# A change to a kernel

A Trainium2 kernel in raw Bass. Each change is traced through the code before it is run; then its result is given, and at the end why.

## The inputs

From the reference program:

~~~python
kernel_name = 'mk_decoder_postln_d2_seqx_r8_b21ea7'
~~~

The reference program's inputs, by name, type and shape:

~~~text
x: float32 [8, 128, 128]
ctx_1024: float32 [8, 128, 128]
fside_BxSxS2_0: float32 [8, 128, 128]
mask_BxSxS2_ik1: int32 [8, 128, 128]
L0_attn_Wq: float32 [128, 128]
L0_attn_bq: float32 [128]
L0_attn_Wk: float32 [128, 128]
L0_attn_bk: float32 [128]
L0_attn_Wv: float32 [128, 128]
L0_attn_bv: float32 [128]
L0_attn_Wo: float32 [128, 128]
L0_attn_bo: float32 [128]
L0_xattn_wq_k: float32 [128, 128]
L0_xattn_wq_b: float32 [128]
L0_xattn_wk_k: float32 [128, 128]
L0_xattn_wk_b: float32 [128]
L0_xattn_wv_k: float32 [128, 128]
L0_xattn_wv_b: float32 [128]
L0_xattn_wo_k: float32 [128, 128]
L0_xattn_wo_b: float32 [128]
L0_ffn_base_w: float32 [128, 128]
L0_ffn_base_b: float32 [128]
L0_ffn_lora_A: float32 [8, 128, 16]
L0_ffn_lora_B: float32 [8, 16, 128]
L0_ffn_router_w: float32 [8, 128]
L0_ffn_router_b: float32 [8]
L1_attn_W1: float32 [128, 128]
L1_attn_bias1: float32 [128]
L1_attn_W2: float32 [128, 128]
L1_attn_bias2: float32 [128]
L1_attn_memory_weights: float32 [41, 128]
L1_xattn_W_Q: float32 [16, 128, 8]
L1_xattn_W_K: float32 [16, 128, 8]
L1_xattn_W_V: float32 [16, 128, 8]
L1_xattn_g_w: float32 [128, 128]
L1_xattn_g_b: float32 [128]
L1_xattn_out_w: float32 [128, 128]
L1_xattn_out_b: float32 [128]
L1_ffn_w1_w: float32 [512, 128]
L1_ffn_w1_s: float32 [512]
L1_ffn_w2_w: float32 [512, 128]
L1_ffn_w2_s: float32 [512]
L1_ffn_h1_w: float32 [512, 512]
L1_ffn_h1_s: float32 [512]
L1_ffn_h2_w: float32 [512, 512]
L1_ffn_h2_s: float32 [512]
L1_ffn_w3_w: float32 [128, 512]
L1_ffn_w3_s: float32 [128]
~~~

## The kernel

This version passes the check below. Parts that the changes do not touch are left out, as marked.

~~~python
from contextlib import ExitStack
import math
import concourse.bass as bass
from concourse import mybir
from concourse.alu_op_type import AluOpType as ALU
F32 = mybir.dt.float32
BF16 = mybir.dt.bfloat16
I32 = mybir.dt.int32
ACT = mybir.ActivationFunctionType
AX = mybir.AxisListType
B, S, D = 8, 128, 128
H, DH = 16, 8
PAIRS = B // 2
HG = 4
COLG = 32
GROUPS = H // HG
UNITS = 2 * GROUPS
E_, R_ = 8, 16
TAPS = 40
POOL_TAPS = 10
PRODUCTS = 3
CHUNKS = 4
HID = 512
KT = HID // 128
EPS = 1e-5
SCALE = 1.0 / math.sqrt(DH)
MASK_DIAG, MASK_HI, MASK_LO = 64000.0, 15616.0, 9.0
A0, A1, RET = 0, 1, 2
CORE_STEPS = 3 * PAIRS
COLS = dict(bq0=0, bk0=1, bq1=2, bk1=3, bias1=4, gb=5, s1=6, s2=10, sh1=14, sh2=18, mw=22)
NCOLS = 22 + TAPS + 1
ROWS = dict(bv0=0, bo0=1, bv1=2, bo1=3, base_b=4, bias2=5, out_b=6, s3=7)
STEPS = [(A0, 0), (A0, 1), (A0, 2), (A1, 0), (A0, 3), (A1, 1), (A1, 2), (A1, 3), (RET, 0), (RET, 1), (RET, 2), (RET, 3)]
STEP_OF = {cp: k for k, cp in enumerate(STEPS)}
SOFTMAX_UNITS = 2 * PAIRS * UNITS
assert all((core == RET) == (k >= 2 * PAIRS) for k, (core, j) in enumerate(STEPS))
def unit(u):
    core, j = STEPS[u // UNITS]
    e, g = (u // GROUPS) % 2, u % GROUPS
    return core, 2 * j + e, g, e
def head_of(g, i):
    return HG * i + g
def seq_no(core, b):
    return 2 * STEP_OF[core, b // 2] + b % 2
def make_schedule():
    at = {}
    def put(step, slot, *items):
        while slot >= UNITS:
            step, slot = step + 1, slot - UNITS
        at.setdefault((step, slot), []).extend(items)
    for k, (core, j) in enumerate(STEPS):
# ... lines 52 to 75 left out
        put(k, 15, ("gate", j))
        put(k, 17, ("experts", j))
        put(k, 18, ("rstd", 2, j))
        put(k, 19, ("apply", 2, j))
        put(k, 20, ("xT", 2, j))
        put(k, 21, ("projP", j))
        for c in range(CHUNKS):
            put(k, 22 + c, ("taps", j, c))
        s = 22 + CHUNKS
        put(k, s, ("memY", j))
        put(k, s + 1, ("rstd", 3, j))
        put(k, s + 2, ("apply", 3, j))
        put(k, s + 3, ("xT", 3, j))
        put(k, s + 3, ("projQ4", j))
        put(k, s + 3, ("bd", RET, j))
        put(k, s + 4, ("silu", j))
    for h in range(2):
        put(0, 1 + h, ("projK", 1, h))
        put(0, 3 + h, ("projV", 1, h))
        put(1, 2 + h, ("projK4", h))
        put(1, 4 + h, ("projV", 2, h))
    for j, first in ((0, 8 * 10 + 1), (1, 8 * 11 + 2)):
        for n, item in enumerate(ffn_items(j)):
            put(0, first + n, item)
    slot = 8 * CORE_STEPS + 3
    for layer in range(3):
        for j in (2, 3):
            if (layer, j) == (0, 3):
                slot = max(slot, 8 * CORE_STEPS + 7)
            for item in ffn_items(j):
                if item[0] == "ff" and item[2] == layer:
                    put(0, slot, item)
                    slot += 1
    for j in (2, 3):
        put(0, slot, ("ffY", j))
        slot += 1
    for item, at_ in [(i, sl) for sl, its in at.items() for i in its if i[0] == "ffY"]:
        j = item[1]
        at[at_].append(("rstd", 5, j))
        put(at_[0], at_[1] + (1 if j < 3 else 0), ("apply", 5, j))
    return {place: sorted(items, key=lambda item: item[0] == "taps") for place, items in at.items()}
def ffn_items(j):
    return ([("ff", j, 0, m) for m in range(KT)] + [("ff", j, layer, m) for layer in (1, 2) for m in range(KT // 2)]
            + [("ffY", j)] * (j < 2))
PROLOGUE = [("projK", 0, 0), ("bd", A0, 0), ("projQ0", 0), ("bd", A0, 1), ("projV", 0, 0),
            ("projK", 0, 1), ("bd", A0, 2), ("bd", A0, 3), ("projQ0", 1), ("projV", 0, 1)]
MISC_USES = dict(rT=1, y=1, xT=1, projQ1=1, projK=1, projV=1, projK4=2, projQ0=1, route=1, experts=2,
                 projP=1, memY=1, projQ4=2, silu=1, center=1, spread=1, retY=1, ffY=1)
WALK_STEPS = CORE_STEPS + 5
def build(nc, t):
    schedule = make_schedule()
    order = [*PROLOGUE]
    for k in range(WALK_STEPS):
        for v in range(UNITS):
            order += schedule.get((k, v), [])
    misc_at, n = {}, 0
    for item in order:
        misc_at[item] = n
        n += MISC_USES.get(item[0], 0)
    n_misc = n
    with ExitStack() as ctx:
        def sb(name, shape, dt=F32):
            return ctx.enter_context(nc.sbuf_tensor(name, shape, dt))
        def sem(name):
            return ctx.enter_context(nc.semaphore(name))
        X = sb("X", [128, B, D])
        XB = sb("XB", [128, B, D])
        Z = sb("Z", [128, B, D])
# ... lines 144 to 173 left out
        lg = sb("lg", [128, 2, E_])
        top = sb("top", [128, 2, 8])
        lsub = sb("lsub", [128, 2, E_])
        lexp = sb("lexp", [128, 2, E_])
        keep = sb("keep", [128, 2, E_])
        kept = sb("kept", [128, 2, E_])
        esum = sb("esum", [128, 2])
        erec = sb("erec", [128, 2])
        wexp = sb("wexp", [128, 2, E_])
        gated = sb("gated", [128, 2, E_, R_])
        gatedT = sb("gatedT", [128, 2 * S])
        axs = sb("axs", [128, 2, E_, R_])
        PADW = TAPS - 1 + S
        pPad = sb("pPad", [128, 2, 2, PADW])
        psum_all = sb("psum_all", [128, 2, 2])
        ptot = sb("ptot", [128, 2, 2])
        mem = ctxT[:, 0:4 * S].rearrange("p (a b s) -> p a b s", a=2, b=2)
        memP = sb("memP", [128, 2, 2, S])
        prod = sb("prod", [128, PRODUCTS, 2, S])
        mwd = sb("mwd", [128, TAPS])
        qa = sb("qa", [128, 2, S])
        qb = sb("qb", [128, 2, S])
        q4T = statT[:, 1, :]
        silu = vals[:, 0, :, :].rearrange("p b d -> p (b d)")
        ret = sb("ret", [128, 2, 2 * S])
        cen = ctxT[:, 4 * S:8 * S].rearrange("p (a n) -> p a n", a=2)
        sq = sb("sq", [128, 2 * S])
        sd = sb("sd", [128, 2 * S])
        rsd = sb("rsd", [128, 2 * S])
        rg = sb("rg", [128, 2 * S])
        rg2 = sb("rg2", [128, 2 * S])
        causalT = sb("causalT", [128, S])
        bdw = bd[:, :, :, :].rearrange("p b h s -> p (b h s)")
        hid = [bdw[:, n * 2048:(n + 1) * 2048].rearrange("p (a m s) -> p a m s", a=2, m=KT) for n in range(3)]
        gateA = probs[:, :, 0:2 * S]
        ysc = sb("ysc", [128, 2, D])
        x5T = statT[:, 0, :].rearrange("p (j n) -> p j n", j=PAIRS)
        w0 = sb("w0", [128, 4, 128])
        w1 = sb("w1", [128, 4, 128])
        wr = sb("wr", [128, 7, 128])
        wm = sb("wm", [128, 2 * 128 + 128 + E_])
        wf = sb("wf", [128, 2, 128])
        wi = gT[:, :, :].rearrange("p b s -> p (b s)").rearrange("p (i n) -> p i n", i=2)
        wo3 = maskHi[:, :, :].rearrange("p b s -> p (b s)").bitcast(F32).rearrange("p (k n) -> p k n", k=KT)
        cols = sb("cols", [128, NCOLS])
        rows = sb("rows", [128, len(ROWS), 128])
        rbr = sb("rbr", [128, E_])
        bqs = sb("bqs", [128, 2])
        ident = sb("ident", [128, 128])
        mats = sb("mats", [128, 2, 128])
        xpos = sb("xpos", [128, 4, 128])
        bfc = sb("bfc", [128, 3, 128], BF16)
        epsc = sb("epsc", [128, 1])
        ps = ctx.enter_context(nc.psum_tensor("ps", [128, 8, 512], F32))
        scores_ps = [ps[:, 0, :], ps[:, 1, :]]
        probsT_ps = [ps[:, 2, :], ps[:, 3, :]]
        out_ps = [ps[:, 4, 0:S], ps[:, 5, 0:S]]
        misc_ps = [ps[:, 6, :], ps[:, 7, :]]
        ld = {name: sem(f"loaded_{name}") for name in t if name != "out"}
        zeroed_bd = [sem(f"zeroed_bd{j}") for j in range(PAIRS)]
        zeroed_vpad = sem("zeroed_vpad")
        consts = sem("consts_ready")
        masks = sem("masks_ready")
        scores = sem("scores")
        negmax = sem("negmax")
        probs_ready = sem("probs_ready")
        probsT = sem("probsT")
        wT = sem("weightsT_ready")
        pv = sem("pv")
        stat_ready = sem("stat_ready")
        vpad_ready = sem("vpad_ready")
        recip_ready = sem("recip_ready")
        rexp_ready = sem("rexp_ready")
        rTs_ready = sem("rTs_ready")
        out_taken = sem("out_taken")
# ... lines 249 to 252 left out
        q4_cos, q4_sin = sem("q4_cos"), sem("q4_sin")
        bd_ready = [[sem(f"bd_ready{j}_{g}") for g in range(GROUPS)] for j in range(PAIRS)]
        kT_ready = [sem("kT0_ready"), sem("kT1_ready")]
        q4_ready = sem("q4T_ready")
        statT_ready = [sem(f"statT{n}_ready") for n in range(3)]
        vals_ready = [sem(f"vals{n}_ready") for n in range(3)]
        mv_ready = sem("variance_ready")
        rstd_ready = sem("rstd_ready")
        x_ready = sem("x_ready")
        xb_ready = sem("xb_ready")
        xTs_ready = sem("xTs_ready")
        lsub_ready = sem("lsub_ready")
        lexp_ready = sem("lexp_ready")
        gated_ready = sem("gated_ready")
        gatedT_ready = sem("gatedT_ready")
        p_ready = sem("p_ready")
        pads = sem("pads_ready")
        taps_done = sem("taps_done")
        products = sem("products")
        pool_taps = sem("pool_taps")
        silu_ready = sem("silu_ready")
        ret_ready = sem("ret_ready")
        cen_ready = sem("cen_ready")
        sq_ready = sem("sq_ready")
        sd_ready = sem("sd_ready")
        rg_ready = sem("rg_ready")
        hid_ps = sem("hidden_in_psum")
        gateA_ready = sem("gateA_ready")
        hid_ready = [sem(f"hidden{n}_ready") for n in range(3)]
        y_ps = sem("ffn_y_in_psum")
        y_free = sem("ffn_y_free")
        out_done = sem("out_done")
        dve_own = sem("dve_own")
        act_own = sem("act_own")
        pool_own = sem("pool_own")
        block = ctx.enter_context(nc.Block())
        def misc(item, n=0):
            at = misc_at[item] + n
            return misc_ps[at % 2], at % 2, at // 2
        def wait_misc(engine, item, n=0):
            _, i, before = misc(item, n)
            engine.wait_ge(misc_ready[i], before + 1)
        def bcast(ap, n):
            return ap.unsqueeze(1).broadcast_to([128, n, ap.shape[-1]])
        def inner(ap, n):
            return ap.unsqueeze(2).broadcast_to([128, ap.shape[-1], n])
        def col(name, n=0):
            return cols[:, COLS[name] + n:COLS[name] + n + 1]
        def row(name):
            return rows[:, ROWS[name], :]
        def pair(tensor, j):
            return tensor[:, 2 * S * j:2 * S * (j + 1)]
        def norm_no(n, j):
            return norm_at[(n, j)]
        norm_at = {}
        for item in order:
            if item[0] == "rstd":
                norm_at[item[1:]] = len(norm_at)
        def xT_no(n, j):
            return [i[1:] for i in order if i[0] == "xT"].index((n, j))
        def split_taps(first, n, c):
            return range(first + n * c // CHUNKS, first + n * (c + 1) // CHUNKS)
        def walk():
            for k in range(WALK_STEPS):
                for v in range(UNITS):
                    yield k, v, schedule.get((k, v), [])
        LAST = UNITS * CORE_STEPS
        bias_of = {0: "bo1", 1: "base_b", 2: "bias2", 3: "out_b"}
        reader, z_seen = [], 0
        for item in order:
# ... lines 323 to 335 left out
            elif kind == "y":
                z_seen += 1
                reader.append((z_ready, z_seen))
            elif kind == "xT":
                reader.append((xTs_ready, xT_no(*arg) + 1))
            elif kind == "route":
                reader.append((routed, arg[0] + 1))
            elif kind == "experts":
                z_seen += 2
                reader += [(gatedT_ready, arg[0] + 1), (z_ready, z_seen)]
            elif kind in ("memY", "retY"):
                z_seen += 2
                reader.append((z_ready, z_seen))
            elif kind == "projP":
                reader.append((p_ready, arg[0] + 1))
            elif kind == "projQ4":
                reader += [(q4_cos, arg[0] + 1), (q4_sin, arg[0] + 1)]
            elif kind == "silu":
                reader.append((silu_ready, arg[0] + 1))
            elif kind == "center":
                reader.append((cen_ready, arg[0] + 1))
            elif kind == "spread":
                reader.append((sd_ready, arg[0] + 1))
            elif kind == "ffY":
                z_seen += 2
                reader.append((y_free, arg[0] + 1))
        misc_total = len(reader)
        assert misc_total == n_misc
        for kind in ("apply", "xT"):
            seen = [i[1:] for i in order if i[0] == kind]
            want = [i[1:] for i in order if i[0] == "rstd" and (kind == "apply" or i[1] < 5)]
            assert seen == want, (kind, seen, want)
        ffn_no, ffn_at, ffn_before, last_in, turn = {}, [], [], {}, 0
        for k in range(WALK_STEPS):
            for v in range(UNITS):
                for item in schedule.get((k, v), []):
                    if item[0] != "ff":
                        continue
                    n = ffn_no[item[1:]] = len(ffn_at)
                    ring = (2, 3) if (k, v) < (CORE_STEPS, 5) else (2, 3, 0, 1, 4, 5)
                    bank = ring[turn % len(ring)]
                    turn += 1
                    ffn_at.append(bank)
                    ffn_before.append(last_in.get(bank))
                    last_in[bank] = item[1:]
        def ffn_ps(item):
            return ps[:, ffn_at[ffn_no[item]], :]
        def hid_reader(item):
            j, layer, m = item
            return hid_ready[layer], (KT if layer == 0 else 2) * j + m + 1
# ... lines 386 to 388 left out
        for item in order:
            if item[0] == "apply" and item[1] in bias_of:
                xb_at[(item[1] + 1, item[2])] = len(xb_at)
        def xb_before(n, j):
            return xb_at[(n, j)] + 1
        def norm_rstd(n, j, pool):
            m = n if n < 5 else 0
            pool.wait_ge(mv_ready, norm_no(n, j) + 1)
            pool.tensor_tensor(rstd[:, m, 2 * j:2 * j + 2], vpe[:, m, 2 * j:2 * j + 2], mhalf[:, :].broadcast_to([128, 2]),
                               ALU.pow).then_inc(pool_own, 1)
            pool.wait_ge(pool_own, norm_no(n, j) + 1)
            pool.tensor_tensor(nmr[:, m, 2 * j:2 * j + 2], nmean[:, m, 2 * j:2 * j + 2], rstd[:, m, 2 * j:2 * j + 2],
                               ALU.mult).then_inc(rstd_ready, 1)
        @block.sync
        def _(sp):
            for name, dst in (("w0", w0[:, :, :]), ("xT0", xT0[:, :]), ("cols", cols[:, :]), ("bfc", bfc[:, :, :]),
                              ("rows", rows[:, :, :]), ("ident", ident[:, :]), ("ctxT", ctxT[:, :]), ("w1", w1[:, :, :]),
                              ("X", X[:, :, :]), ("maskI", maskI[:, :, :]), ("gT", gT[:, :, :]), ("wr", wr[:, :, :]),
                              ("xpos", xpos[:, :, :])):
                sp.dma_start(dst, t[name]).then_inc(ld[name], 16)
            def spread_heads(core, j):
                sp.wait_ge(zeroed_bd[j], 1)
# ... lines 411 to 427 left out
            for name, dst in (("wm", wm[:, :]), ("rbr", rbr[:, :]), ("wf", wf[:, :, :]), ("causalT", causalT[:, :]),
                              ("mats", mats[:, :, :])):
                sp.dma_start(dst, t[name]).then_inc(ld[name], 16)
            for k, v, items in walk():
                for item in items:
# ... lines 433 to 438 left out
                if (k, v) == (STEP_OF[A0, 3] + 1, 2):
# ... lines 440 to 444 left out
                    sp.wait_ge(statT_ready[0], 2)
                    sp.dma_start(wh[:, :, :, :], t["wh"]).then_inc(ld["wh"], 16)
                if (k, v) == (8, 2):
                    sp.wait_ge(wT, 16 * GROUPS)
                    sp.wait_ge(scores, 16 * GROUPS)
                    sp.dma_start(wi[:, :, :], t["wi"]).then_inc(ld["wi"], 16)
                    sp.dma_start(wo3[:, :, :], t["wo3"]).then_inc(ld["wo3"], 16)
            sp.wait_ge(out_done, 16 * PAIRS)
        @block.gpsimd
        def _(pool):
            pool.memset(mhalf[:, :], -0.5)
            pool.memset(epsc[:, :], EPS)
            pool.memset(pPad[:, :, :, :], 0.0).then_inc(pads, 1)
            for j in (2, 3):
                pool.memset(bd[:, 2 * j:2 * j + 2, :, :], 0.0).then_inc(zeroed_bd[j], 1)
# ... lines 460 to 473 left out
            def bass_diag(flat):
                return bass.AP(flat.tensor, flat.offset, [list(flat.ap[0]), [GROUPS * COLG, HG], [COLG + DH, GROUPS], [1, DH]])
            stage_in(A0, 0, 0)
            for b in range(B):
                if b == 0:
                    pool.wait_ge(ld["X"], 16)
                    pool.wait_ge(ld["rows"], 16)
                if b % 2 == 0:
                    pool.tensor_tensor(XB[:, b:b + 2, :], X[:, b:b + 2, :], bcast(row("bo0"), 2), ALU.add).then_inc(xb_ready, 1)
            for k, v, items in walk():
                nxt = None
# ... lines 485 to 490 left out
                for item in items:
# ... lines 492 to 499 left out
                    if item[0] == "taps":
                        j, c = item[1:]
                        for i in split_taps(TAPS - POOL_TAPS, POOL_TAPS, c):
# ... lines 503 to 507 left out
                            pool.tensor_tensor(memP[:, j % 2, :, :], memP[:, j % 2, :, :], prod[:, n % PRODUCTS, :, :],
                                               ALU.add).then_inc(pool_taps, 1)
                    if item[0] == "rstd":
                        norm_rstd(item[1], item[2], pool)
                    if item[0] == "apply" and item[1] in bias_of:
                        n, j = item[1:]
                        pool.wait_ge(x_ready, norm_no(n, j) + 1)
                        pool.tensor_tensor(XB[:, 2 * j:2 * j + 2, :], X[:, 2 * j:2 * j + 2, :], bcast(row(bias_of[n]), 2),
                                           ALU.add).then_inc(xb_ready, 1)
        @block.scalar
        def _(act):
            own = [0]
            def link(ins):
                own[0] += 1
                ins.then_inc(act_own, 1)
                act.wait_ge(act_own, own[0])
            def ready(item, n=0):
                bank, i, before = misc(item, n)
                act.wait_ge(misc_ready[i], before + 1)
                return bank
            def exps(u):
                core, b, g, e = unit(u)
                act.wait_ge(negmax, u + 1)
                if u >= 2:
                    act.wait_ge(probsT, u - 1)
                for i in range(HG):
                    last = act.activation(probs[:, u % 2, S * i:S * (i + 1)], scores_ps[u % 2][:, S * i:S * (i + 1)], ACT.Exp,
                                          bias=nmax[:, u % UNITS, i:i + 1],
                                          accum_out=rowsum[:, e, head_of(g, i):head_of(g, i) + 1])
                last.then_inc(probs_ready, 1)
            def run(item):
# ... lines 539 to 544 left out
                elif kind == "projQ0":
                    h, = arg
                    bank = ready(item)
                    act.wait_ge(consts, 1)
                    act.activation(statT[:, 0, 512 * h:512 * (h + 1)], bank, ACT.Identity, bias=bqs[:, 0:1],
                                   scale=SCALE).then_inc(statT_ready[0], 1)
                elif kind == "projQ1":
                    j, = arg
                    bank = ready(item)
                    act.activation(pair(statT[:, 1, :], j), bank[:, 0:2 * S], ACT.Identity, bias=bqs[:, 1:2],
                                   scale=SCALE).then_inc(statT_ready[1], 1)
                elif kind == "rT":
                    c, b = arg
# ... lines 558 to 566 left out
                elif kind == "apply":
# ... lines 568 to 571 left out
                        act.wait_ge(xb_ready, xb_before(n, j))
                    for b in (2 * j, 2 * j + 1):
                        last = act.activation(X[:, b, :], Z[:, b, :], ACT.Identity, bias=nmr[:, m, b:b + 1],
                                              scale=rstd[:, m, b:b + 1])
                    last.then_inc(x_ready, 1)
                elif kind == "gate":
                    j, = arg
                    act.wait_ge(lsub_ready, j + 1)
                    act.activation(lexp[:, :, :], lsub[:, :, :], ACT.Exp).then_inc(lexp_ready, 1)
                elif kind == "experts":
                    j, = arg
                    bank = ready(item)
                    act.copy(gatedT[:, :], bank[:, 0:2 * S]).then_inc(gatedT_ready, 1)
                elif kind == "projP":
                    j, = arg
                    bank = ready(item)
                    act.wait_ge(pads, 1)
                    if j >= 2:
                        act.wait_ge(taps_done, 2 * (TAPS - POOL_TAPS) * (j - 1))
                    for e in range(2):
                        last = act.activation(pPad[:, j % 2, e, TAPS - 1:PADW], bank[:, S * e:S * (e + 1)], ACT.Identity,
                                              bias=col("bias1"), accum_out=psum_all[:, j % 2, e:e + 1])
                    last.then_inc(p_ready, 1)
                elif kind == "taps":
                    j, c = arg
                    for i in split_taps(TAPS - POOL_TAPS, POOL_TAPS, c):
                        n = i - (TAPS - POOL_TAPS) + POOL_TAPS * j
                        src = pPad[:, j % 2, :, TAPS - 1 - i:TAPS - 1 - i + S]
                        if i == TAPS - POOL_TAPS:
                            act.wait_ge(p_ready, j + 1)
                            act.wait_ge(consts, 2)
                            if j >= 2:
                                wait_misc(act, ("memY", j - 2))
                            if j >= 1:
                                act.wait_ge(pool_taps, n)
                            act.activation(memP[:, j % 2, :, :], src, ACT.Copy, scale=mwd[:, i:i + 1]).then_inc(pool_taps, 1)
                        else:
                            if n >= PRODUCTS:
                                act.wait_ge(pool_taps, n - PRODUCTS + 1)
                            act.activation(prod[:, n % PRODUCTS, :, :], src, ACT.Copy, scale=mwd[:, i:i + 1]).then_inc(products, 1)
                elif kind == "silu":
                    j, = arg
                    bank = ready(item)
                    act.activation(pair(silu, j), bank[:, 0:2 * S], ACT.Silu, bias=col("gb")).then_inc(silu_ready, 1)
                elif kind == "center":
                    j, = arg
                    bank = ready(item)
# ... lines 619 to 628 left out
                elif kind == "ff":
                    j, layer, m = arg
                    act.wait_ge(hid_ps, ffn_no[arg] + 1)
                    if layer == 0:
# ... lines 633 to 636 left out
                        act.activation(gateA[:, m % 2, :], ffn_ps(arg)[:, 0:2 * S], ACT.Silu,
                                       scale=col("s1", m)).then_inc(gateA_ready, 1)
                    else:
                        if j >= 2 and m == 0:
                            if layer == 1:
                                act.wait_ge(hid_ps, ffn_no[(j - 2, 2, 1)] + 1)
                            else:
                                wait_misc(act, ("ffY", j - 2))
                        if j < 2:
                            act.wait_ge(scores, UNITS * (STEP_OF[RET, layer - 1] + 1))
# ... lines 647 to 651 left out
            act.memzero(vpad[:, :, :, :]).then_inc(zeroed_vpad, 1)
            act.wait_ge(ld["cols"], 16)
            for item in PROLOGUE:
                run(item)
# ... lines 656 to 663 left out
        def _(dve):
# ... lines 665 to 667 left out
            def link(ins):
                own[0] += 1
                ins.then_inc(dve_own, 1)
                dve.wait_ge(dve_own, own[0])
            def ready(item, n=0):
                bank, i, before = misc(item, n)
                dve.wait_ge(misc_ready[i], before + 1)
                return bank
            def row_max(u):
                dve.wait_ge(scores, u + 1)
                dve.tensor_reduce(nmax[:, u % UNITS, :], scores_ps[u % 2].rearrange("p (h k) -> p h k", h=HG), AX.X,
                                  ALU.max, negate=True).then_inc(negmax, 1)
            def take_weights(u):
                core, b, _, _ = unit(u)
                dve.wait_ge(probsT, u + 1)
                if u >= 3:
                    dve.wait_ge(pv, u - 2)
                src = probsT_ps[u % 2].rearrange("p (h q) -> p h q", h=HG)
                if core == A0:
                    dve.tensor_copy(weightsT[:, u % 3, :, :], src).then_inc(wT, 1)
                else:
                    if u == UNITS * STEP_OF[A1, 0]:
                        dve.wait_ge(ld["gT"], 16)
                    dve.tensor_tensor(weightsT[:, u % 3, :, :], src, bcast(gT[:, b, :], HG), ALU.mult).then_inc(wT, 1)
            def decay(u):
                g = u % GROUPS
                dve.wait_ge(scores, u + 1)
                if u == 16 * GROUPS:
                    dve.wait_ge(ld["causalT"], 16)
                dve.wait_ge(pv, u - 2)
                dve.tensor_tensor(weightsT[:, u % 3, :, :], scores_ps[u % 2].rearrange("p (h q) -> p h q", h=HG),
                                  bcast(causalT[:, :], HG), ALU.mult).then_inc(wT, 1)
            def stats(n, sequences, last_op):
                m = n if n < 5 else 0
                z_count[0] += len(sequences)
                last_op.then_inc(z_ready, len(sequences))
                dve.wait_ge(z_ready, z_count[0])
                for b in sequences:
                    last = dve.bn_stats(st6[:, b % 2, :], Z[:, b, :])
                link(last)
                for b in sequences:
                    last = dve.bn_aggr(mv[:, m, b, :], st6[:, b % 2, :])
                link(last)
            def add_eps(n, j):
                m = n if n < 5 else 0
                dve.tensor_scalar(vpe[:, m, 2 * j:2 * j + 2], mv[:, m, 2 * j:2 * j + 2, 1], EPS, None, ALU.add)
                dve.tensor_scalar(nmean[:, m, 2 * j:2 * j + 2], mv[:, m, 2 * j:2 * j + 2, 0], -1.0, None, ALU.mult).then_inc(mv_ready, 1)
            def add_pair(n, j, bank):
                dve.wait_ge(xb_ready, xb_before(n, j))
                stats(n, (2 * j, 2 * j + 1), dve.tensor_tensor(
                    Z[:, 2 * j:2 * j + 2, :], bank[:, 0:2 * D].rearrange("p (e d) -> p e d", e=2),
                    XB[:, 2 * j:2 * j + 2, :], ALU.add))
            def run(item):
                kind, arg = item[0], item[1:]
                if kind == "projV":
# ... lines 723 to 728 left out
                    else:
                        dve.wait_ge(ld["rows"], 16)
                        ins = dve.tensor_tensor(dst, src, bcast(row("bv0" if c == 0 else "bv1"), 4), ALU.add)
                    ins.then_inc(vals_ready[c], 1)
                elif kind == "projK4":
                    h, = arg
                    dst = statT[:, 2, 512 * h:512 * (h + 1)].rearrange("p (b s) -> p b s", b=4)
                    dve.wait_ge(ld["xpos"], 16)
                    bank = ready(item)
                    dve.tensor_tensor(dst, bank.rearrange("p (b s) -> p b s", b=4), bcast(xpos[:, 2, :], 4), ALU.mult).then_inc(k4_cos, 1)
# ... lines 739 to 755 left out
                elif kind == "outT":
# ... lines 757 to 760 left out
                    if n >= 2:
                        core, b_, _, _ = unit(GROUPS * (n - 2))
                        wait_misc(dve, ("y", core, b_))
                    dve.tensor_tensor(outT[:, b % 2, :], out_ps[b % 2], rTs[:, b % 2, :], ALU.mult).then_inc(out_taken, 1)
                elif kind == "y":
                    c, b = arg
# ... lines 767 to 772 left out
                elif kind == "route":
                    j, = arg
                    bank = ready(item)
                    dve.wait_ge(ld["rbr"], 16)
                    both = bank[:, 0:2 * (128 + E_)].rearrange("p (e n) -> p e n", e=2)
                    dve.tensor_tensor(lg[:, :, :], both[:, :, 128:], bcast(rbr[:, :], 2), ALU.add)
# ... lines 779 to 784 left out
                elif kind == "gate":
                    j, = arg
                    dve.wait_ge(lexp_ready, j + 1)
                    link(dve.tensor_tensor(kept[:, :, :], keep[:, :, :], lexp[:, :, :], ALU.mult))
                    link(dve.tensor_reduce(esum[:, :], kept[:, :, :], AX.X, ALU.add))
                    link(dve.reciprocal(erec[:, :], esum[:, :]))
                    for e in range(2):
                        last = dve.tensor_scalar(wexp[:, e, :], kept[:, e, :], erec[:, e:e + 1], 2.0, ALU.mult, ALU.mult)
                    link(last)
                    for e in range(2):
                        last = dve.tensor_tensor(gated[:, e, :, :], axs[:, e, :, :], inner(wexp[:, e, :], R_), ALU.mult)
                    last.then_inc(gated_ready, 1)
                elif kind == "experts":
                    j, = arg
                    bank = ready(item, 1)
                    add_pair(2, j, bank)
                elif kind == "taps":
                    j, c = arg
                    if c == 0:
                        dve.wait_ge(p_ready, j + 1)
                        if j == 0:
                            dve.wait_ge(consts, 2)
                        if j >= 2:
                            wait_misc(dve, ("memY", j - 2))
                        link(dve.tensor_scalar(ptot[:, j % 2, :], psum_all[:, j % 2, :], col("mw"), None, ALU.mult))
                    for i in split_taps(0, TAPS - POOL_TAPS, c):
                        for e in range(2):
                            acc, src = mem[:, j % 2, e, :], pPad[:, j % 2, e, TAPS - 1 - i:TAPS - 1 - i + S]
                            if i == 0:
                                last = dve.tensor_scalar(acc, src, mwd[:, 0:1], ptot[:, j % 2, e:e + 1], ALU.mult, ALU.add)
                            else:
                                dve.wait_ge(taps_done, tap_count[0] - 1)
                                last = dve.scalar_tensor_tensor(acc, src, mwd[:, i:i + 1], acc, ALU.mult, ALU.add)
                            last.then_inc(taps_done, 1)
                            tap_count[0] += 1
                    if c == CHUNKS - 1:
                        assert tap_count[0] == 2 * (TAPS - POOL_TAPS) * (j + 1)
                elif kind == "memY":
                    j, = arg
                    bank = ready(item)
                    add_pair(3, j, bank)
                elif kind == "projQ4":
                    j, = arg
                    bank = ready(item)
                    if j:
                        dve.wait_ge(q4_ready, j)
                    else:
                        dve.wait_ge(statT_ready[2], 2)
                    dve.tensor_tensor(qa[:, :, :], bank[:, 0:2 * S].rearrange("p (e s) -> p e s", e=2), bcast(xpos[:, 0, :], 2),
                                      ALU.mult).then_inc(q4_cos, 1)
                    bank = ready(item, 1)
                    dve.tensor_tensor(qb[:, :, :], bank[:, 0:2 * S].rearrange("p (e s) -> p e s", e=2),
                                      bcast(xpos[:, 1, :], 2), ALU.mult).then_inc(q4_sin, 1)
                    dve.wait_ge(q4_sin, j + 1)
                    dve.tensor_tensor(pair(q4T, j).rearrange("p (e s) -> p e s", e=2), qa[:, :, :], qb[:, :, :],
                                      ALU.add).then_inc(q4_ready, 1)
                elif kind == "grab":
                    b, = arg
                    n = 2 * B + b
                    dve.wait_ge(pv, GROUPS * (n + 1))
                    if b >= 4:
                        wait_misc(dve, ("center", b // 2 - 2))
                    dve.tensor_copy(ret[:, (b // 2) % 2, S * (b % 2):S * (b % 2 + 1)], out_ps[b % 2]).then_inc(out_taken, 1)
                elif kind == "center":
                    j, = arg
                    dve.wait_ge(cen_ready, j + 1)
                    if j >= 1:
                        wait_misc(dve, ("spread", j - 1))
                    dve.tensor_tensor(sq[:, :], cen[:, j % 2, :], cen[:, j % 2, :], ALU.mult).then_inc(sq_ready, 1)
                elif kind == "spread":
# ... lines 855 to 859 left out
                    if j >= 1:
                        wait_misc(dve, ("retY", j - 1))
                    dve.tensor_tensor(rg2[:, :], rg[:, :], pair(silu, j), ALU.mult).then_inc(rg_ready, 1)
                elif kind == "ff" and arg[1] == 0:
                    j, _, m = arg
# ... lines 865 to 885 left out
            for j in (0, 1):
                dve.memset(bd[:, 2 * j:2 * j + 2, :, :], 0.0).then_inc(zeroed_bd[j], 1)
            dve.wait_ge(ld["cols"], 16)
            dve.tensor_scalar(bqs[:, 0:1], col("bq0"), SCALE, None, ALU.mult)
            dve.tensor_scalar(bqs[:, 1:2], col("bq1"), SCALE, None, ALU.mult).then_inc(consts, 1)
            dve.tensor_scalar(mwd[:, :], cols[:, COLS["mw"] + 1:COLS["mw"] + 1 + TAPS], col("mw"), None,
                              ALU.subtract).then_inc(consts, 1)
            for item in PROLOGUE:
                run(item)
            row_max(0)
            for k, v, items in walk():
                u = UNITS * k + v
                if k == 0 and v == 1:
                    dve.wait_ge(ld["maskI"], 16)
                    dve.tensor_scalar(maskHi[:, :, :], maskI[:, :, :], -1.0, MASK_HI, ALU.add, ALU.mult)
                    dve.tensor_scalar(maskLo[:, :, :], maskI[:, :, :], -1.0, MASK_LO, ALU.add, ALU.mult).then_inc(masks, 1)
                if u + 1 < SOFTMAX_UNITS:
                    row_max(u + 1)
# ... lines 904 to 912 left out
        def _(pe):
            def use(item, n=0):
                bank, i, before = misc(item, n)
                if before:
                    pe.wait_ge(*reader[misc_at[item] + n - 2])
                return bank, misc_ready[i]
            def unit_scores(u):
# ... lines 920 to 931 left out
                if core == A0:
                    if u == 0:
                        pe.wait_ge(ld["bfc"], 16)
                    pe.matmul(out, bfc[:, 0, :], bcast(bfc[:, 1, :], HG), start=True, stop=False)
                elif core == A1:
# ... lines 937 to 940 left out
                pe.matmul(out, stat[:, e, :], bd[:, b, HG * g:HG * (g + 1), :].rearrange("p h s -> p (h s)"),
                          start=(core == RET), stop=True).then_inc(scores, 1)
            def unit_transposes(u):
                pe.wait_ge(probs_ready, u + 1)
                if u >= 2:
                    pe.wait_ge(wT, u - 1)
                for i in range(HG):
                    last = pe.transpose(probsT_ps[u % 2][:, S * i:S * (i + 1)], probs[:, u % 2, S * i:S * (i + 1)], ident[:, :])
                last.then_inc(probsT, 1)
            def unit_pv(u):
                n, g, e = u // GROUPS, u % GROUPS, (u // GROUPS) % 2
                pe.wait_ge(wT, u + 1)
                if g == 0:
                    pe.wait_ge(vpad_ready, n + 1)
                    if n >= 2:
                        pe.wait_ge(out_taken, n - 1)
                for i in range(HG):
                    block = slice(COLG * i, COLG * (i + 1))
                    last = pe.matmul(out_ps[e][block, :], vpad[:, e, head_of(g, i), :], weightsT[:, u % 3, i, :],
                                     start=(g == 0), stop=(g == GROUPS - 1), tile_position=(0, COLG * i))
                last.then_inc(pv, 1)
            def run(item):
                kind, arg = item[0], item[1:]
                if kind in ("projK", "projQ0", "projV"):
                    c, h = arg if kind != "projQ0" else (0, *arg)
                    src = xT0 if c == 0 else ctxT
                    pe.wait_ge(ld["xT0" if c == 0 else "ctxT"], 16)
                    pe.wait_ge(ld[("w0", "w1", "wr")[c]], 16)
                    w = (w0, w1, wr)[c]
                    bank, rd = use(item)
# ... lines 971 to 978 left out
                elif kind == "projK4":
                    h, = arg
                    for n in range(2):
                        bank, rd = use(item, n)
                        pe.wait_ge(ld["wr"], 16)
                        pe.matmul(bank, wr[:, 2 + n, :], ctxT[:, 512 * h:512 * (h + 1)], start=True, stop=True).then_inc(rd, 1)
                elif kind == "projQ1":
                    j, = arg
                    bank, rd = use(item)
                    pe.wait_ge(xTs_ready, xT_no(0, j) + 1)
                    pe.matmul(bank[:, 0:2 * S], w1[:, 1, :], xTs[:, 0, :], start=True, stop=True).then_inc(rd, 1)
                elif kind == "rT":
                    c, b = arg
                    bank, rd = use(item)
                    pe.wait_ge(rexp_ready, seq_no(c, b) + 1)
                    pe.transpose(bank[:, 0:S], rexp[:, b % 2, :, :].rearrange("p h d -> p (h d)"), ident[:, :]).then_inc(rd, 1)
                elif kind == "y":
                    c, b = arg
                    bank, rd = use(item)
                    pe.wait_ge(out_taken, seq_no(c, b) + 1)
                    pe.matmul(bank[:, 0:D], outT[:, b % 2, :], (w0, w1)[c][:, 3, :], start=True, stop=True).then_inc(rd, 1)
                elif kind == "xT":
                    n, j = arg
# ... lines 1002 to 1006 left out
                elif kind == "route":
                    j, = arg
                    bank, rd = use(item)
                    pe.wait_ge(ld["wm"], 16)
                    pe.wait_ge(xTs_ready, xT_no(1, j) + 1)
                    N = 128 + E_
# ... lines 1013 to 1016 left out
                elif kind == "experts":
                    j, = arg
                    bank, rd = use(item)
                    pe.wait_ge(gated_ready, j + 1)
                    for e in range(2):
                        last = pe.transpose(bank[:, S * e:S * (e + 1)], gated[:, e, :, :].rearrange("p a b -> p (a b)"), ident[:, :])
                    last.then_inc(rd, 1)
                    bank, rd = use(item, 1)
                    pe.wait_ge(gatedT_ready, j + 1)
                    for e in range(2):
                        pe.matmul(bank[:, D * e:D * (e + 1)], xTs[:, 1, S * e:S * (e + 1)], wm[:, 0:128], start=True, stop=False)
                        last = pe.matmul(bank[:, D * e:D * (e + 1)], gatedT[:, S * e:S * (e + 1)], wm[:, 128:256],
                                         start=False, stop=True)
                    last.then_inc(rd, 1)
                elif kind == "projP":
                    j, = arg
                    bank, rd = use(item)
                    pe.wait_ge(ld["wf"], 16)
                    pe.wait_ge(xTs_ready, xT_no(2, j) + 1)
                    pe.matmul(bank[:, 0:2 * S], wf[:, 0, :], xTs[:, 2, :], start=True, stop=True).then_inc(rd, 1)
                elif kind == "memY":
                    j, = arg
                    bank, rd = use(item)
                    pe.wait_ge(taps_done, 2 * (TAPS - POOL_TAPS) * (j + 1))
                    pe.wait_ge(pool_taps, POOL_TAPS * (j + 1))
                    for e in range(2):
                        pe.matmul(bank[:, D * e:D * (e + 1)], mem[:, j % 2, e, :], wf[:, 1, :], start=True, stop=False)
                        last = pe.matmul(bank[:, D * e:D * (e + 1)], memP[:, j % 2, e, :], wf[:, 1, :], start=False, stop=True)
                    last.then_inc(rd, 1)
                elif kind == "projQ4":
                    j, = arg
                    for n in range(2):
                        bank, rd = use(item, n)
                        pe.wait_ge(xTs_ready, xT_no(3, j) + 1)
                        pe.matmul(bank[:, 0:2 * S], wr[:, n, :], xTs[:, 3, :], start=True, stop=True).then_inc(rd, 1)
                elif kind == "silu":
                    j, = arg
                    bank, rd = use(item)
                    pe.matmul(bank[:, 0:2 * S], wr[:, 5, :], xTs[:, 3, :], start=True, stop=True).then_inc(rd, 1)
                elif kind == "center":
                    j, = arg
                    bank, rd = use(item)
                    pe.wait_ge(ld["mats"], 16)
                    pe.wait_ge(out_taken, 2 * B + 2 * j + 2)
                    pe.matmul(bank[:, 0:2 * S], mats[:, 1, :], ret[:, j % 2, :], start=True, stop=True).then_inc(rd, 1)
                elif kind == "spread":
                    j, = arg
                    bank, rd = use(item)
                    pe.wait_ge(sq_ready, j + 1)
                    pe.matmul(bank[:, 0:2 * S], mats[:, 0, :], sq[:, :], start=True, stop=True).then_inc(rd, 1)
                elif kind == "retY":
                    j, = arg
# ... lines 1069 to 1073 left out
                elif kind == "ff":
                    j, layer, m = arg
                    n = ffn_no[arg]
                    if n == 0:
                        pe.wait_ge(ld["wi"], 16)
                    if ffn_before[n]:
                        pe.wait_ge(*hid_reader(ffn_before[n]))
# ... lines 1081 to 1092 left out
                    else:
                        if layer == 1 and j == 0:
                            pe.wait_ge(ld["wh"], 16)
                        pe.wait_ge(hid_ready[layer - 1], KT * (j + 1) if layer == 1 else 2 * (j + 1))
                        for half in range(2):
# ... lines 1098 to 1102 left out
                elif kind == "ffY":
                    j, = arg
                    bank, rd = use(item)
                    if j == 0:
                        pe.wait_ge(ld["wo3"], 16)
                    pe.wait_ge(hid_ready[2], 2 * (j + 1))
                    for e in range(2):
# ... lines 1110 to 1113 left out
            for item in PROLOGUE:
                run(item)
            pe.wait_ge(ld["ident"], 16)
            unit_scores(0)
            for k, v, items in walk():
# ... lines 1119 to 1127 left out
_IN = {"float32": F32, "bfloat16": BF16, "int32": I32}
def shape_constants():
# ... lines 1130 to 1139 left out
    scale = (base[None, :] ** power).astype(f)
# ... lines 1141 to 1143 left out
    sign = np.tile(np.array([-1, 1], f), half)
# ... lines 1145 to 1148 left out
    xpos = np.stack([np.tile(a.T, (H, 1)) for a in tables], 1)
# ... lines 1150 to 1153 left out
    return dict(ident=eye, mats=mats, bfc=bfc, xpos=xpos, causalT=causal)
def lay_out(i):
    import numpy as np
    def blocks(w):
        return w.reshape(-1, 128, w.shape[-1]).transpose(1, 0, 2)
    def heads(w):
        return w.transpose(1, 0, 2).reshape(D, D)
    def swapped(w):
        return w.reshape(D, -1, 2)[:, :, ::-1].reshape(D, D)
# ... lines 1163 to 1189 left out
def kernel(**inputs):
    import numpy as np
    import concourse.bacc as bacc
    from concourse.bass_utils import run_bass_kernel_spmd
    nc = bacc.Bacc("TRN2", target_bir_lowering=False, num_devices=1)
    arrays = lay_out({name: np.asarray(a) for name, a in inputs.items()}) | shape_constants()
    t = {name: nc.dram_tensor(f"in_{name}", a.shape, _IN[a.dtype.name], kind="ExternalInput").ap()
         for name, a in arrays.items()}
    t["out"] = nc.dram_tensor("out", (128, B, D), F32, kind="ExternalOutput").ap()
    build(nc, t)
    r = run_bass_kernel_spmd(nc, [{f"in_{name}": a for name, a in arrays.items()}], core_ids=[0])
    return np.ascontiguousarray(r.results[0]["out"].transpose(1, 0, 2))
~~~

## The check

Each version is built for the chip and then run in the instruction-level simulator with its race detector on. The run must end, and the outputs must be finite and agree with the reference within bounds. A version can fail by a data race, a semaphore race, a deadlock, NaN or inf, wrong values, a read of memory that it has not written, or a refusal by the build. The simulator fills memory that was never written with NaN and refuses most reads of bytes that still belong to an earlier tile. The race detector takes semaphore waits and drains, with what follows from them, as order. Queue order serves between TensorE's matmuls and transposes, except in the row-tile case below; on another engine it does not order a compute instruction's write after an earlier compute instruction's read, whatever the distance. It also counts as data races, when nothing orders them, two engines on one PSUM bank and 32-partition quadrant, reads included; two matmuls from different row tiles of one tiling mode into one bank and quadrant; and two Pool instructions in which different Q7 cores both read or both write the same 16 partitions, the cores being counted from each operand's start partition. A wait on an engine's compute instruction covers its earlier compute instructions. Most reads of SBUF or PSUM bytes last written under another tensor's name are refused, padding included.

## Change 1, to the kernel above

~~~diff
--- before.py
+++ after.py
@@ -17,7 +17,9 @@
 UNITS = 2 * GROUPS
 E_, R_ = 8, 16
 TAPS = 40
+PE_TAPS = 16
 POOL_TAPS = 10
+DVE_TAPS = TAPS - PE_TAPS - POOL_TAPS
 PRODUCTS = 3
 CHUNKS = 4
 HID = 512
@@ -91,6 +93,7 @@
         put(k, s + 4, ("silu", j))
     for h in range(2):
         put(0, 1 + h, ("projK", 1, h))
+        put(1, 6 + h, ("tapW", h))
         put(0, 3 + h, ("projV", 1, h))
         put(1, 2 + h, ("projK4", h))
         put(1, 4 + h, ("projV", 2, h))
@@ -121,6 +124,7 @@
             ("projK", 0, 1), ("bd", A0, 2), ("bd", A0, 3), ("projQ0", 1), ("projV", 0, 1)]
 MISC_USES = dict(rT=1, y=1, xT=1, projQ1=1, projK=1, projV=1, projK4=2, projQ0=1, route=1, experts=2,
                  projP=1, memY=1, projQ4=2, silu=1, center=1, spread=1, retY=1, ffY=1)
+TAPS_DONE = 2 * DVE_TAPS + 1
 WALK_STEPS = CORE_STEPS + 5
 def build(nc, t):
     schedule = make_schedule()
@@ -189,6 +193,7 @@
         ptot = sb("ptot", [128, 2, 2])
         mem = ctxT[:, 0:4 * S].rearrange("p (a b s) -> p a b s", a=2, b=2)
         memP = sb("memP", [128, 2, 2, S])
+        tapW = sb("tapW", [128, PE_TAPS, 128])
         prod = sb("prod", [128, PRODUCTS, 2, S])
         mwd = sb("mwd", [128, TAPS])
         qa = sb("qa", [128, 2, S])
@@ -227,7 +232,8 @@
         ps = ctx.enter_context(nc.psum_tensor("ps", [128, 8, 512], F32))
         scores_ps = [ps[:, 0, :], ps[:, 1, :]]
         probsT_ps = [ps[:, 2, :], ps[:, 3, :]]
-        out_ps = [ps[:, 4, 0:S], ps[:, 5, 0:S]]
+        out_ps = [ps[:, 4, 0:S], ps[:, 4, S:2 * S]]
+        mem_ps = ps[:, 5, 0:2 * S]
         misc_ps = [ps[:, 6, :], ps[:, 7, :]]
         ld = {name: sem(f"loaded_{name}") for name in t if name != "out"}
         zeroed_bd = [sem(f"zeroed_bd{j}") for j in range(PAIRS)]
@@ -268,6 +274,8 @@
         p_ready = sem("p_ready")
         pads = sem("pads_ready")
         taps_done = sem("taps_done")
+        pe_taps = sem("pe_taps")
+        tapW_ready = sem("tapW_ready")
         products = sem("products")
         pool_taps = sem("pool_taps")
         silu_ready = sem("silu_ready")
@@ -587,11 +595,18 @@
                     bank = ready(item)
                     act.wait_ge(pads, 1)
                     if j >= 2:
-                        act.wait_ge(taps_done, 2 * (TAPS - POOL_TAPS) * (j - 1))
+                        act.wait_ge(taps_done, TAPS_DONE * (j - 1))
                     for e in range(2):
                         last = act.activation(pPad[:, j % 2, e, TAPS - 1:PADW], bank[:, S * e:S * (e + 1)], ACT.Identity,
                                               bias=col("bias1"), accum_out=psum_all[:, j % 2, e:e + 1])
                     last.then_inc(p_ready, 1)
+                elif kind == "tapW":
+                    h, = arg
+                    act.wait_ge(ld["ident"], 16)
+                    act.wait_ge(consts, 2)
+                    for n in range(PE_TAPS * h // 2, PE_TAPS * (h + 1) // 2):
+                        last = act.activation(tapW[:, n, :], ident[:, :], ACT.Copy, scale=mwd[:, DVE_TAPS + n:DVE_TAPS + n + 1])
+                    last.then_inc(tapW_ready, 1)
                 elif kind == "taps":
                     j, c = arg
                     for i in split_taps(TAPS - POOL_TAPS, POOL_TAPS, c):
@@ -807,7 +822,7 @@
                         if j >= 2:
                             wait_misc(dve, ("memY", j - 2))
                         link(dve.tensor_scalar(ptot[:, j % 2, :], psum_all[:, j % 2, :], col("mw"), None, ALU.mult))
-                    for i in split_taps(0, TAPS - POOL_TAPS, c):
+                    for i in split_taps(0, DVE_TAPS, c):
                         for e in range(2):
                             acc, src = mem[:, j % 2, e, :], pPad[:, j % 2, e, TAPS - 1 - i:TAPS - 1 - i + S]
                             if i == 0:
@@ -818,7 +833,12 @@
                             last.then_inc(taps_done, 1)
                             tap_count[0] += 1
                     if c == CHUNKS - 1:
-                        assert tap_count[0] == 2 * (TAPS - POOL_TAPS) * (j + 1)
+                        dve.wait_ge(taps_done, tap_count[0])
+                        dve.wait_ge(pe_taps, j + 1)
+                        dve.tensor_tensor(mem[:, j % 2, :, :], mem[:, j % 2, :, :], mem_ps.rearrange("p (e s) -> p e s", e=2),
+                                          ALU.add).then_inc(taps_done, 1)
+                        tap_count[0] += 1
+                        assert tap_count[0] == TAPS_DONE * (j + 1)
                 elif kind == "memY":
                     j, = arg
                     bank = ready(item)
@@ -1034,10 +1054,22 @@
                     pe.wait_ge(ld["wf"], 16)
                     pe.wait_ge(xTs_ready, xT_no(2, j) + 1)
                     pe.matmul(bank[:, 0:2 * S], wf[:, 0, :], xTs[:, 2, :], start=True, stop=True).then_inc(rd, 1)
+                elif kind == "taps":
+                    j, c = arg
+                    if c == 0:
+                        pe.wait_ge(tapW_ready, 2)
+                        pe.wait_ge(p_ready, j + 1)
+                        if j >= 1:
+                            pe.wait_ge(taps_done, TAPS_DONE * j)
+                    for i in split_taps(DVE_TAPS, PE_TAPS, c):
+                        last = pe.matmul(mem_ps, tapW[:, i - DVE_TAPS, :], pPad[:, j % 2, :, TAPS - 1 - i:TAPS - 1 - i + S],
+                                         start=(i == DVE_TAPS), stop=(i == DVE_TAPS + PE_TAPS - 1))
+                    if c == CHUNKS - 1:
+                        last.then_inc(pe_taps, 1)
                 elif kind == "memY":
                     j, = arg
                     bank, rd = use(item)
-                    pe.wait_ge(taps_done, 2 * (TAPS - POOL_TAPS) * (j + 1))
+                    pe.wait_ge(taps_done, TAPS_DONE * (j + 1))
                     pe.wait_ge(pool_taps, POOL_TAPS * (j + 1))
                     for e in range(2):
                         pe.matmul(bank[:, D * e:D * (e + 1)], mem[:, j % 2, e, :], wf[:, 1, :], start=True, stop=False)
~~~

### Trace

1. The hunks, in order.
   - Constants: PE_TAPS = 16, DVE_TAPS = 40-16-10 = 14, TAPS_DONE = 29.
   - Schedule: items `("tapW", 0)` and `("tapW", 1)` at step 1, slots 6 and 7.
   - SBUF: `tapW` [128,16,128] fp32, 8192 bytes per partition.
   - PSUM: `out_ps` moves from banks 4 and 5 to bank 4 columns 0:128 and 128:256. `mem_ps` is bank 5 columns 0:256.
   - Semaphores: `pe_taps`, `tapW_ready`.
   - ACT: the projP wait becomes TAPS_DONE*(j-1), and a tapW branch is added.
   - DVE: 14 taps, then an add of `mem_ps` into `mem`, counted on `taps_done`.
   - PE: a taps branch with 16 matmuls over four chunks, and the memY threshold becomes 29*(j+1).

2. Tap partition. `split_taps(0, 14, c)` gives 0-2, 3-6, 7-9, 10-13. `split_taps(14, 16, c)` gives 14-17, 18-21, 22-25, 26-29. ACT and Pool keep 30-39. Every tap from 0 to 39 occurs once. `start=(i == 14)` is met once, in chunk 0, and `stop` at i = 29 in chunk 3. The sum is complete.

3. tapW values. ACT writes `tapW[:, n, :]` as ident scaled by the per-partition column `mwd[:, 14+n]`, a diagonal matrix. Used as stationary, its transpose times pPad multiplies partition p by its own weight, which is the tap's meaning. ACT waits for `ld["ident"]` at 16 and `consts` at 2. Half 0 writes n = 0..7 and half 1 writes 8..15, each raising `tapW_ready` once, so PE's wait for 2 covers all sixteen.

4. Operands. The matmul output is 256 fp32 columns, 1024 bytes inside one 2048-byte bank. The moving operand is [128,2,128] from pPad with its partitions in dim 0. The largest slice start is TAPS-1-14 = 25 and the smallest is 10, so ends lie at 153 and 138, inside PADW = 167. DVE's add has one PSUM input and one SBUF input and writes SBUF fp32. These are legal.

5. taps_done for j = 0: DVE makes 28 tap increments, waits for 28, waits `pe_taps` 1, and the add makes 29. For j = 1 the count reaches 58, for j = 2 it reaches 87, for j = 3 it reaches 116. The PE wait before j = 1 is 29, so chunk 0 cannot overwrite `mem_ps` before the preceding add has read it. memY waits 29, 58, 87, 116, each after the add. The in-place add cannot race with the last tap, since DVE waits on `tap_count[0]` first.

6. pPad reuse. projP for j = 2 writes slot 0 after `taps_done` 29. That add followed `pe_taps` 1, raised by the last matmul of j = 0, so PE's reads are covered with DVE's. Pool's and ACT's reads of slot 0 keep their own unchanged waits, and memY's `pool_taps` threshold stays 10*(j+1).

7. Could the new waits form a cycle? A1 pairs are at steps 3, 5, 6, 7. For j = 1 chunk 3 is at 5*8+25 = 65, and j = 2 chunk 0 is at 6*8+22 = 70, later in the walk. In the same slot PE runs chunk 3 and DVE waits for it. PE's earlier instructions of that slot are in left-out lines, so the full cycle test cannot be made here. The printed order shows none.

8. Accumulation bits. `mem_ps` has bank 5 to itself until the late FFN ring. Its last chunk is at 7*8+25 = 81, while banks 4 and 5 join the ring only from (12, 5) = 101. In bank 4, `start=(g == 0)` for sequence n clears the whole bank's bits in each quadrant, as the Trainium skill's PSUM page states, but sequence n-1 has issued all four of its groups before then, since u rises through each sequence. Cleared bits leave its data intact. Values survive this sharing.

9. Does the sharing survive as a bank access? `unit_pv` is untouched: for g = 0 PE waits `wT` at u+1, `vpad_ready` at n+1, and for n >= 2 `out_taken` at n-1. That `out_taken` value says sequences 0..n-2 have been read. Sequence n-1 may still be unread. Before the change its bytes were in the other bank. Now both are in bank 4, and each sequence's four column tiles write all four quadrants.

10. First trip: n = 0 writes bank 4 columns 0:128 with u = 0..3. n = 1, u = 4, has no `out_taken` wait, only `wT` 5 and `vpad_ready` 2. DVE reads sequence 0 in outT, `dve.tensor_tensor(outT[:, b % 2, :], out_ps[b % 2], rTs[:, b % 2, :], ...)`. Middle trip: n = 9, u = 36, waits `out_taken` 8, so sequence 8's read is not named. Last trip: n = 23 waits `out_taken` 22, while `grab` of sequence 22 raises 23.

11. Could `wT` close it? A wait on DVE's instruction covers its earlier ones, so it would if outT of sequence n-1 preceded `take_weights(4n)` in DVE's stream. `take_weights(u)` itself asks only `probsT` u+1 and `pv` u-2, so weights for u = 4n can be taken with `pv` at 4n-2, before sequence n-1 is complete. outT uses reciprocals that travel rexp, PE's rT transpose into a misc bank, then rTs before its multiply. That chain depends on the final group's row sums, and points to a slot after the next unit's weights. The placement of outT and grab is in left-out lines of `make_schedule` and the DVE loop, so this order is inferred, not printed.

12. Could another PE wait close it? `y` waits `out_taken` at seq_no+1, which names the read, but it would have to precede `pv(4n)` on PE. The `n-1` threshold and the b % 2 halves express the intended overlap: PE fills one sequence's output while DVE drains the other. `vpad_ready` n+1 concerns the next values and names no output read. The same gap exists for `grab` against the next retention sequence, whose `decay` waits only `pv` u-2.

13. The Trainium skill's PSUM page says two engines on one bank and quadrant collide even at disjoint columns. PE writing columns 128:256 beside DVE reading 0:128 of bank 4 is therefore a race despite separate bytes.

14. Weighing: tap arithmetic, counts and the `mem_ps` handshake close on printed lines. Bank 4 shared by both output halves stays guarded by a wait that was sized for two banks. Only an unseen early placement of every outT and grab would rescue it. The forecast is a data race on PSUM bank 4 between `unit_pv` and DVE's output reads, starting with sequence 1 against sequence 0.

Verdict before the run: it fails with a data race (chance of passing: 23 in 100).

### Result

The version failed with a data race.

~~~text
PsumBankConflict: PSUM bank conflict (core 0): DVE READ(ps) and the earlier PE WRITE(ps) both use PSUM bank 4, partitions 0-31, and nothing orders them: the earlier instruction is PE instruction #78 and engine DVE is only synchronized with PE instructions through #77.
Prior Instruction I-3160 :  PE Matmult wait:S[vpad_ready]>=2 out=[dt.float32@ps_set+2176:[[4096, 32], [1, 128]]] in=[dt.float32@weightsT_set+512:[[1536, 128], [1, 128]], dt.float32@vpad_set+512:[[1024, 128], [1, 32]]] start_tensor_calc=True stop_tensor_calc=False tile_size=(128, 32) tile_position=(0, 0) 
Current Instruction I-1688 : DVE TensorTensor wait:S[pv]>=4 out=[dt.float32@outT_set:[[256, 128], [1, 128]]] in=[dt.float32@ps_set+2048:[[4096, 128], [1, 128]], dt.float32@rTs_set:[[256, 128], [1, 128]]] op=AluOpType.mult  update:S[out_taken]++1
~~~

## Trying a fix

Steps 9 and 13 found this: instruction I-3160, `unit_pv` for sequence 1, writes bank 4 at +2176 while I-1688 reads sequence 0 at +2048. A repair needs separate output banks; a ring-guarded misc use can hold the tap sum without adding waits to `unit_pv`.

~~~diff
--- before.py
+++ after.py
@@ -136,5 +136,5 @@
     for item in order:
         misc_at[item] = n
-        n += MISC_USES.get(item[0], 0)
+        n += int(item[2] == CHUNKS - 1) if item[0] == "taps" else MISC_USES.get(item[0], 0)
     n_misc = n
     with ExitStack() as ctx:
@@ -233,6 +233,5 @@
         scores_ps = [ps[:, 0, :], ps[:, 1, :]]
         probsT_ps = [ps[:, 2, :], ps[:, 3, :]]
-        out_ps = [ps[:, 4, 0:S], ps[:, 4, S:2 * S]]
-        mem_ps = ps[:, 5, 0:2 * S]
+        out_ps = [ps[:, 4, 0:S], ps[:, 5, 0:S]]
         misc_ps = [ps[:, 6, :], ps[:, 7, :]]
         ld = {name: sem(f"loaded_{name}") for name in t if name != "out"}
@@ -275,5 +274,4 @@
         pads = sem("pads_ready")
         taps_done = sem("taps_done")
-        pe_taps = sem("pe_taps")
         tapW_ready = sem("tapW_ready")
         products = sem("products")
@@ -357,4 +355,6 @@
             elif kind == "projP":
                 reader.append((p_ready, arg[0] + 1))
+            elif kind == "taps" and arg[1] == CHUNKS - 1:
+                reader.append((taps_done, TAPS_DONE * (arg[0] + 1)))
             elif kind == "projQ4":
                 reader += [(q4_cos, arg[0] + 1), (q4_sin, arg[0] + 1)]
@@ -835,6 +835,7 @@
                     if c == CHUNKS - 1:
                         dve.wait_ge(taps_done, tap_count[0])
-                        dve.wait_ge(pe_taps, j + 1)
-                        dve.tensor_tensor(mem[:, j % 2, :, :], mem[:, j % 2, :, :], mem_ps.rearrange("p (e s) -> p e s", e=2),
+                        bank = ready(item)
+                        dve.tensor_tensor(mem[:, j % 2, :, :], mem[:, j % 2, :, :],
+                                          bank[:, 0:2 * S].rearrange("p (e s) -> p e s", e=2),
                                           ALU.add).then_inc(taps_done, 1)
                         tap_count[0] += 1
@@ -1057,14 +1058,13 @@
                 elif kind == "taps":
                     j, c = arg
-                    if c == 0:
+                    if c == CHUNKS - 1:
+                        bank, rd = use(item)
                         pe.wait_ge(tapW_ready, 2)
                         pe.wait_ge(p_ready, j + 1)
-                        if j >= 1:
-                            pe.wait_ge(taps_done, TAPS_DONE * j)
-                    for i in split_taps(DVE_TAPS, PE_TAPS, c):
-                        last = pe.matmul(mem_ps, tapW[:, i - DVE_TAPS, :], pPad[:, j % 2, :, TAPS - 1 - i:TAPS - 1 - i + S],
-                                         start=(i == DVE_TAPS), stop=(i == DVE_TAPS + PE_TAPS - 1))
-                    if c == CHUNKS - 1:
-                        last.then_inc(pe_taps, 1)
+                        for i in range(DVE_TAPS, DVE_TAPS + PE_TAPS):
+                            last = pe.matmul(bank[:, 0:2 * S], tapW[:, i - DVE_TAPS, :],
+                                             pPad[:, j % 2, :, TAPS - 1 - i:TAPS - 1 - i + S],
+                                             start=(i == DVE_TAPS), stop=(i == DVE_TAPS + PE_TAPS - 1))
+                        last.then_inc(rd, 1)
                 elif kind == "memY":
                     j, = arg
~~~

Banks 4 and 5 again separate consecutive sequences, which the `out_taken` wait was sized for. All sixteen PE taps run in the last chunk, in one misc use; DVE waits for it, and `taps_done` at 29*(j+1) frees the bank. Four extra uses shift the ring's parity, and both `order` loops count them. The remaining risk is a left-out line that fixes misc order or closes a wait cycle; it looks small. Chance of passing: 85 in 100.

The patched version passed the check.

The run confirms that the patched version passes the simulator check; it was not run on a chip. The patch cures the fault: neighbouring sequences use separate banks again, and the tap sum is kept, guarded by the misc ring. It gives up the spread of PE's sixteen products over four chunks, and the bank that the change reserved for them. The sentence "A repair needs separate output banks" before the patch is too strong: a wait in `unit_pv` for the read of the preceding sequence would also order the reported pair, but that was not tried.

## Why change 1 failed

The deciding rule, given by the check, is that two engines must not use one bank and quadrant when nothing orders them; by the Trainium skill's PSUM page two engines there at once collide even at disjoint columns. Before the change the same waits in `unit_pv` were enough, because neighbouring sequences used banks 4 and 5. A chip would be harmed when the accesses overlap: the page reports an error and wrong data for readers. This kernel on a chip is not run.

The trace in hindsight. Steps 9, 10 and 13 decided it, and they hold.

Two side remarks are false. Step 11 says `take_weights` "asks only `probsT` u+1 and `pv` u-2"; at u = 24 it also waits `ld["gT"]`. Step 12 says `decay` "waits only `pv` u-2"; it first waits `scores` u+1, and `causalT` at u = 64. Neither adds an order for the output reads. Step 6 also speaks of Pool's reads of pPad slot 0, which no printed line supports: the printed Pool tap line reads `memP` and `prod`, and ACT reads `pPad` to make the products.

Step 11 inferred the placement of `outT` from left-out lines; the message settles it for sequences 0 and 1. Whether the `grab` pairs of step 12 would have raced in the shared bank is not settled; the patched version separates their banks too. Its pass shows no deadlock for its own waits, but leaves the cycle question of step 7 open for the waits of change 1.

To carry over. When a change packs both halves of a PSUM double buffer into one bank and they share a quadrant, check that something orders the producer's write after the other engine's read of the previous half, since a wait sized for two banks names only the read two turns back.
